# A change to a kernel

A Trainium2 kernel in Tile for eight cores. Each change is traced through the code before it is run; then its result is given, and at the end why.

## The inputs

The reference program's inputs, by name, type and shape, before any split over the cores:

~~~text
x: bfloat16 [2708, 128]
adj: bfloat16 [2708, 2708]
L0_gnn_Wq: bfloat16 [128, 128]
L0_gnn_bq: bfloat16 [128]
L0_gnn_Wk: bfloat16 [128, 128]
L0_gnn_bk: bfloat16 [128]
L0_gnn_Wv: bfloat16 [128, 128]
L0_gnn_bv: bfloat16 [128]
L0_gnn_Ws: bfloat16 [128, 128]
L0_gnn_bs: bfloat16 [128]
L0_gnn_Wb: bfloat16 [384, 1]
L1_gnn_msg_w: bfloat16 [128, 256]
L1_gnn_msg_b: bfloat16 [128]
L1_gnn_upd_w: bfloat16 [128, 256]
L1_gnn_upd_b: bfloat16 [128]
L1_gnn_ln_w: bfloat16 [128]
L1_gnn_ln_b: bfloat16 [128]
~~~

## The kernel

This version passes the check below. Parts that the changes do not touch are left out, as marked.

~~~python
import numpy as np
import ml_dtypes
from concourse import mybir
import concourse.bass as bass
N = 2708
D = 128
NP = 8
R = 113
CS = 341
NT = NP * CS
NB = 11
G = NT // NB
GP = CS // NB
TT = 13
NPS = 5
SL = TT * 128
KT = [(0, 5), (5, 9), (9, 13)]
GRP = [([0], 0, 5, 636), ([1, 2], 5, 13, 1020)]
# ... lines 19 to 21 left out
Alu = mybir.AluOpType
Act = mybir.ActivationFunctionType
AX = mybir.AxisListType
F32 = mybir.dt.float32
F16 = mybir.dt.float16
BF = mybir.dt.bfloat16
I32 = mybir.dt.int32
U32 = mybir.dt.uint32
U16 = mybir.dt.uint16
def input_shard_spec():
    return {}
def _consts():
# ... lines 34 to 45 left out
    kk = np.concatenate([np.arange(b - a) for a, b in KT])
    f32[:, 88:101] = p[:, None] + 128 * kk[None, :]
# ... lines 48 to 52 left out
def pieces(a, b):
    return [(o, min(512, b - o)) for o in range(a, b, 512)]
def kernel(tc, ins, outs):
    nc = tc.nc
    V, S, P, PE, SY = nc.vector, nc.scalar, nc.gpsimd, nc.tensor, nc.sync
# ... lines 58 to 61 left out
    with tc.sbuf_pool(name="w", bufs=1) as w, tc.sbuf_pool(name="wk", bufs=2) as wk, \
            tc.psum_pool(name="ps", bufs=1) as ps:
        def psum(tag, shape, dt=F32, bufs=1):
            return ps.tile(shape, dt, name=tag, tag=tag, bufs=bufs)
# ... lines 66 to 69 left out
        xo = w.tile([128, 3, D], BF, name="xo")
        S.dma_start(out=bc[:], in_=db[:, :])
        P.memset(xs[64:96, 2, 512:1024], 0.0)
        P.memset(xo[96:128, :, :], 0.0)
        pid = SY.partition_id()
        SY.dma_start(out=adjt[0][0:R, 0:N], in_=adj[bass.DynSlice(pid, R, 24), :])
        SY.dma_start(out=adjt[1][0:R, 0:N], in_=adj[bass.DynSlice(pid + 8, R, 24), :])
# ... lines 77 to 83 left out
        for t in range(3):
            n = R if t < 2 else 112
            SY.dma_start(out=xo[0:n, t, :], in_=x[bass.DynSlice(pid + 8 * t, n, 24), :])
        SY.dma_start(out=xo[112:113, 2, :], in_=x[bass.DynSlice(lastrow, 1), :])
        Wq = w.tile([128, 2, D], BF, name="Wqs")
        Wk = w.tile([128, D], BF, name="Wk")
        Wv = w.tile([128, D], BF, name="Wv")
        brow = w.tile([1, 5, D], BF, name="brow")
# ... lines 92 to 94 left out
        for k, nm in enumerate(["L0_gnn_bq", "L0_gnn_bs"]):
            SY.dma_start(out=brow[0:1, k, :], in_=ins[nm][:].rearrange("(o f) -> o f", o=1))
        bkc16 = w.tile([128, 1], BF, name="bkc16")
        SY.dma_start(out=bkc16[:], in_=ins["L0_gnn_bk"][:].rearrange("(f o) -> f o", o=1))
        SY.dma_start(out=Wv[:], in_=ins["L0_gnn_Wv"][:, :])
        SY.dma_start(out=brow[0:1, 2, :], in_=ins["L0_gnn_bv"][:].rearrange("(o f) -> o f", o=1))
        Wb3 = w.tile([128, 3, D], BF, name="Wb3")
        SY.dma_start(out=Wb3[:], in_=ins["L0_gnn_Wb"][:, :].rearrange("(k f) o -> (o k) f", k=3).partition_broadcast(128))
        mw = w.tile([128, 256], BF, name="mw")
        uw = w.tile([128, 256], BF, name="uw")
        SY.dma_start(out=mw[:], in_=ins["L1_gnn_msg_w"][:, :])
        SY.dma_start(out=uw[:], in_=ins["L1_gnn_upd_w"][:, :])
        for k, nm in ((3, "L1_gnn_msg_b"), (4, "L1_gnn_upd_b")):
            SY.dma_start(out=brow[0:1, k, :], in_=ins[nm][:].rearrange("(o f) -> o f", o=1))
        lnw = w.tile([128, 2, D], BF, name="lnw")
        SY.dma_start(out=lnw[:, 0, :], in_=ins["L1_gnn_ln_w"][:].partition_broadcast(128))
        SY.dma_start(out=lnw[:, 1, :], in_=ins["L1_gnn_ln_b"][:].partition_broadcast(128))
        pidc = w.tile([128, 1], F32, name="pidc")
        SY.dma_start(out=pidc[:], in_=did[bass.DynSlice(pid, 1), :].rearrange("a b -> (a b)").partition_broadcast(128))
        ident = bc[:, 0:128]
# ... lines 115 to 124 left out
        shf = fc[:, 115:203].bitcast(I32).rearrange("p (t b) -> p t b", b=NB)
        dum = w.tile([128, 512], BF, name="dum")
        V.memset(dum[:], 0.0)
        sm = ps.tile([128, 512], F32, name="sm")
        pk = ps.tile([128, 512], F32, name="pk")
        pk2 = ps.tile([128, 512], F32, name="pk2")
        pdum = psum("pf", [128, 512], F32, NPS)
        for _ in range(13):
            PE.matmul(pdum[:], dum[:, 0:128], dum[:], start=True, stop=True)
        S.preload_act_table_set("natural_log_exp_and_others")
        for t in range(3):
            V.memset(adjt[t][:, N:NT], 0.0)
        capt = w.tile([128, G], F16, name="capt")
        V.memset(capt[:], CAP - 40.0)
        magic = w.tile([128, 2], F32, name="magic")
        V.memset(magic[:, 0:1], MAGIC)
        V.memset(magic[:, 1:2], -MAGIC)
        onesb = w.tile([1, 128], BF, name="onesb")
        V.memset(onesb[:], 1.0)
        iE0 = w.tile([128, 640], F16, name="iE0")
        P.iota(iE0[:], [[1, 640]], base=0, channel_multiplier=0, allow_small_or_imprecise_dtypes=True)
        iE = w.tile([128, 640], F16, name="iE")
        V.tensor_scalar(iE[:], iE0[:], 0.5, None, Alu.add)
        xT = w.tile([128, NP, CS], BF, name="xT")
        P.memset(xT[:, :, 339:341], 0.0)
# ... lines 150 to 161 stand in the diff
        for t in range(3):
            E = (KT[t][1] - KT[t][0]) * 128
            P.memset(st[t][:, E:E + 1], 1.0)
        wsb = [w.tile([128, G + 1], F16, name=f"wsb{t}") for t in range(3)]
        R2 = [w.tile([128, G + 1], F16, name=f"R2{t}") for t in range(3)]
        for t in range(3):
            P.memset(wsb[t][:, 0:1], 0.0)
            P.memset(R2[t][:, 0:1], 0.0)
        sid = w.tile([128, NB + 1, 128], F16, name="sid")
        for b in range(NB):
            V.tensor_scalar(sid[:, b, :], ident, float(2048 + 2 ** b if b else 2048), None, Alu.mult)
        V.tensor_copy(sid[:, NB, :], ident)
        halfr = w.tile([1, 128 + G], F16, name="halfr")
# ... lines 175 to 184 stand in the diff
            pt = psum("pf", [128, 2, 512], BF, NPS)
            for q in range(2):
                for ct in range(3):
                    n = 128 if ct < 2 else 83
                    PE.transpose(pt[:, q, ct * 128:ct * 128 + n], xs[0:n, ct, (q0 + q) * 128:(q0 + q + 1) * 128],
                                 ident[0:n, 0:n])
            (S.copy if q0 < 4 else V.tensor_copy)(xT[:, q0:q0 + 2, 0:339], pt[:, :, 0:339])
        ST = w.tile([128, SL], F16, name="ST")
        Sm = w.tile([128, TT, 128], BF, name="Sm")
        idxw = w.tile([128, TT * 8], U16, name="idxw")
        Gs = w.tile([128, TT], F32, name="Gs")
        V2 = w.tile([128, TT], F32, name="V2")
        bs = w.tile([128, TT], F32, name="bs")
        ro = w.tile([128, TT, 2], F32, name="ro")
        tot = w.tile([128, 3], F16, name="tot")
        offs = w.tile([128, 3, 3], F32, name="offs")
        R1 = [w.tile([128, 512], F16, name=f"R1{t}") for t in range(3)]
        mask = [w.tile([128, NT], BF, name=f"mask{t}") for t in range(3)]
        def pkv(t):
            return pk2[:, 0:G] if t == 2 else pk[:, t * 256:t * 256 + G]
        clt = [w.tile([128, 640], F16, name=f"cl{t}") for t in range(3)]
        def masks(t):
            V.tensor_scalar(mask[t][0:R, :], adjt[t][0:R, :], 0.0, None, Alu.not_equal)
        def words(t, a=0, b=NB + 2):
            mv = mask[t][0:R, :].rearrange("p (c q) -> p q c", q=8)
            for i in range(a, b):
                if i == 0:
                    PE.matmul(pkv(t), halfr[0:1, 0:128], halfr[0:1, 128:128 + G], start=True, stop=False)
                else:
                    PE.matmul(pkv(t), sid[0:R, i - 1, :], mv[:, :, (i - 1) % NB::NB], start=False, stop=(i == NB + 1))
        def counts(t):
            mf = wk.tile([128, G], F32, name="mf")
            S.activation(mf[:], pkv(t), Act.Identity, bias=magic[:, 0:1], scale=1.0 / 2048)
            with nc.allow_low_precision(reason="counts are integers, exact up to the slot capacity"):
                S.activation(R2[t][:, 1:G + 1], mf[:], Act.Identity, bias=magic[:, 1:2], accum_out=tot[:, t:t + 1])
            P.tensor_scalar(offs[:, t, 2:3], tot[:, t:t + 1], 0.5, None, Alu.mult)
        def prefix(t):
            PE.matmul(sm[:, 2 * t:2 * t + 1], tri, tot[:, t:t + 1], start=True, stop=True)
            PE.matmul(sm[:, 2 * t + 1:2 * t + 2], tri1, tot[:, t:t + 1], start=True, stop=True)
            V.tensor_scalar(offs[:, t, 0:2], sm[:, 2 * t:2 * t + 2], CAP, -CAP, Alu.min, Alu.max)
            P.tensor_copy(R1[t][:, 0:1], offs[:, t, 0:1])
            P.tensor_copy(R3[:, t, 1:2], offs[:, t, 0:1])
        def dist(t):
            k0, k1 = KT[t]
            E = (k1 - k0) * 128
            cl = clt[t]
            S.activation(cl[:, 0:E], iE[:, 0:E], Act.Abs, bias=offs[:, t, 1:2])
        def select(t):
            k0, k1 = KT[t]
            E = (k1 - k0) * 128
            V.tensor_tensor_scan(R1[t][:, 1:G], capt[:, 0:G - 1], R2[t][:, 1:G], offs[:, t, 0:1], Alu.min, Alu.add)
            V.tensor_scalar(ST[:, k0 * 128:k1 * 128], clt[t][:, 0:E], offs[:, t, 2:3], None, Alu.is_lt)
        def starts(t):
            E = (KT[t][1] - KT[t][0]) * 128
            P.tensor_scalar(st[t][:, 0:E], iE0[:, 0:E], offs[:, t, 0:1], None, Alu.is_equal)
        def diffs(t):
            V.scalar_tensor_tensor(wsb[t][:, 1:G + 1], pkv(t), 1.0 / 2048, R2[t][:, 1:G + 1], Alu.mult, Alu.subtract)
            V.tensor_tensor(R1[t][:, G:2 * G], wsb[t][:, 1:G + 1], wsb[t][:, 0:G], Alu.subtract)
        def fetch(t, a, b):
            for k in range(a, b):
                lh = ST[:, k * 128:(k + 1) * 128]
                pf = psum("pf", [128, 512], F32, NPS)
                PE.matmul(pf[:, 0:2 * G], lh, R1[t][:, 0:2 * G], start=True, stop=False)
                PE.matmul(pf[:, G:2 * G], lh, R2[t][:, 0:G], start=False, stop=True)
                sg = wk.tile([128, G], BF, name="sg", bufs=3)
                S.activation(sg[:], pf[:, 0:G], Act.Sign, bias=ebias[:, k:k + 1], scale=-1.0,
                             accum_out=Gs[:, k:k + 1])
                jk = wk.tile([128, G], BF, name="jk")
                V.scalar_tensor_tensor(jk[:], sg[:], 1.0, pf[:, G:2 * G], Alu.add, Alu.mult,
                                       accum_out=V2[:, k:k + 1])
        def rowof(t):
            k0, k1 = KT[t]
            for k in range(k0, k1):
                PE.matmul(sm[:, 8 + 2 * k:10 + 2 * k], ST[:, k * 128:(k + 1) * 128], R3[:, t, :], start=True, stop=True)
            V.tensor_copy(ro[:, k0:k1, :], sm[:, 8 + 2 * k0:8 + 2 * k1].rearrange("p (t c) -> p t c", c=2))
        def decode(grp):
            tiles, k0, k1, gn = grp
            T = k1 - k0
            sl = slice(k0, k1)
            Vi = wk.tile([128, 8], I32, name="Vi")
            V.tensor_scalar(Vi[:, 0:T], V2[:, sl], 1024.0, 1023.5, Alu.mult, Alu.add)
            kin = wk.tile([128, 8], F32, name="kin")
            V.tensor_tensor(kin[:, 0:T], ecol[:, sl], ro[:, sl, 1], Alu.subtract)
            yield
            cx = wk.tile([128, 8], I32, name="cx")
            V.tensor_scalar(cx[:, 0:T], Vi[:, 0:T], 11, None, Alu.arith_shift_right)
            bits = wk.tile([128, 8, NB], I32, name="bits")
            V.tensor_tensor(bits[:, 0:T, :], Vi[:, 0:T].unsqueeze(2).to_broadcast([128, T, NB]),
                            shf[:, 0:T, :], Alu.logical_shift_right)
            yield
            V.tensor_scalar(bits[:, 0:T, :], bits[:, 0:T, :], 1, None, Alu.bitwise_and)
            V.tensor_tensor(kin[:, 0:T], kin[:, 0:T], cx[:, 0:T], Alu.subtract)
            yield
            cb_ = wk.tile([128, 8, NB], F32, name="cb_")
            V.tensor_tensor_scan(cb_[:, 0:T, :].rearrange("p t b -> p (t b)"), nfirst[:, 0:T * NB],
                                 bits[:, 0:T, :].rearrange("p t b -> p (t b)"), 0.0, Alu.mult, Alu.add)
            yield
            V.tensor_tensor(cb_[:, 0:T, :], cb_[:, 0:T, :], kin[:, 0:T].unsqueeze(2).to_broadcast([128, T, NB]),
                            Alu.is_le)
            yield
            V.tensor_reduce(bs[:, sl], cb_[:, 0:T, :], AX.X, Alu.add)
            yield
            jf = wk.tile([128, 8], F16, name="jf")
            V.scalar_tensor_tensor(jf[:, 0:T], Gs[:, sl], NB * 0.5, bs[:, sl], Alu.mult, Alu.add)
            yield
            rw = wk.tile([128, 8, 8], F16, name="rw")
            V.tensor_tensor(rw[:, 0:T, :], jf[:, 0:T].unsqueeze(2).to_broadcast([128, T, 8]),
                            blk.unsqueeze(1).to_broadcast([128, T, 8]), Alu.mult)
            yield
            pw = sm[:, 40 + k0 * 8:40 + k1 * 8]
            PE.matmul(pw[:, 0:T * 8], wrapm, rw[:, 0:T, :].rearrange("p t q -> p (t q)"), start=True, stop=True)
            V.tensor_scalar(idxw[:, k0 * 8:k1 * 8], pw[:, 0:T * 8], float(NB * (G - 2) // 2), float(NT - 1),
                            Alu.add, Alu.min)
        def gather(grp, table):
            tiles, k0, k1, gn = grp
            P.indirect_copy(xe[:, k0 * 128:k0 * 128 + gn, :], table[:].rearrange("p q (c o) -> p (q c) o", o=1),
                            idxw[:, k0 * 8:k1 * 8], True)
        P.tensor_copy(R3[:, :, 0], rid.to_broadcast([128, 3]))
        Qs = w.tile([128, SL], F16, name="Qs")
# ... lines 304 to 310 stand in the diff
                PE.transpose(pt[:, t * 128:(t + 1) * 128], xo[:, t, :], ident)
            S.copy(xoT[:].rearrange("p t f -> p (t f)"), pt[:, 0:384])
        def queries():
            for a, dst in ((0, qs), (1, xr)):
                pq = psum("pf", [128, 4, 128], F32, NPS)
                PE.matmul(pq[:, 0:3, :], onesb[:], brow[0:1, a:a + 1, :].to_broadcast([1, 3, D]), start=True, stop=False)
                for t in range(3):
                    PE.matmul(pq[:, t, :], xoT[:, t, :], Wq[:, a, :], start=False, stop=(t == 2))
# ... lines 319 to 328 stand in the diff
            for t in tiles:
                a, b = KT[t]
                for (o, n) in pieces(a * 128, b * 128):
                    pq = psum("pf", [128, 512], F32, NPS)
                    PE.matmul(pq[:, 0:n], qs[:, t, :], ST[:, o:o + n], start=True, stop=True)
                    S.copy(Qs[:, o:o + n], pq[:, 0:n])
        M, E = 96, 640
        brk = w.tile([M, E], F32, name="brk")
        def breaks():
            for (o, n) in pieces(0, E):
                pb = psum("pf", [128, 512], F32, NPS)
                mm = []
                for t in range(3):
                    Et = (KT[t][1] - KT[t][0]) * 128
                    f1 = min(o + n, Et)
                    if f1 > o:
                        mm.append((mkw[:, 68 - 32 * t:68 - 32 * t + M], st[t][:, o:f1], slice(0, f1 - o)))
                    r0 = max(o, E - Et)
                    lo, m = E - o - n + 1, o + n - r0
                    mm.append((mkw[:, 64 - 32 * t:64 - 32 * t + M], st[t][:, lo:lo + m][:, ::-1], slice(r0 - o, n)))
                for i, (lh, rh, sl) in enumerate(mm):
                    PE.matmul(pb[0:M, sl], lh, rh, start=(i == 0), stop=(i == len(mm) - 1))
                S.copy(brk[:, o:o + n], pb[0:M, 0:n])
        def onehot(grp):
            tiles, k0, k1, gn = grp
            for k in range(k0, k1, 4):
                m = min(4, k1 - k)
                pt = psum("pf", [128, 8, 128], F16, NPS)
                for j in range(m):
                    PE.transpose(pt[:, j, :], ST[:, (k + j) * 128:(k + j + 1) * 128], sid[:, NB, :])
                S.copy(Sm[:, k:k + m, :], pt[:, 0:m, :])
        bkc = w.tile([128, 1], F32, name="bkc")
        P.tensor_copy(bkc[:], bkc16[:])
        w13 = w.tile([128, D], F32, name="w13")
        w23 = w.tile([128, D], F32, name="w23")
# ... lines 364 to 371 stand in the diff
            V.tensor_tensor(xx[:], xo[:], xr[:], Alu.add)
        x1 = w.tile([128, 3, D], F32, name="x1")
        x1b = w.tile([128, 3, D], BF, name="x1b")
        SC = float(1.0 / np.sqrt(32.0))
        mv0 = w.tile([128, 3, 2], F32, name="mv0")
        rs0 = w.tile([128, 3], F32, name="rs0")
        xeT = xe[:].rearrange("p e o -> p (e o)")
        pr = w.tile([128, SL], BF, name="pr")
        fb = w.tile([M, E], F32, name="fb")
# ... lines 381 to 388 stand in the diff
            for (o, n) in pieces(grp[1] * 128, grp[2] * 128):
                pkk = psum("pf", [128, 512], F32, NPS)
                PE.matmul(pkk[:, 0:n], Wk[:], xeT[:, o:o + n], start=True, stop=True)
                V.scalar_tensor_tensor(pr[:, o:o + n], pkk[:, 0:n], bkc[:], Qs[:, o:o + n], Alu.add, Alu.mult)
        def values(k0, k1):
            for k in range(k0, k1, 4):
                m = min(4, k1 - k)
                pvp = psum("pf", [128, 512], F32, NPS)
                for j in range(m):
                    PE.matmul(pvp[:, j * 128:(j + 1) * 128].rearrange("p (c h) -> p c h", h=4), onesb[:], bvT,
                              start=(j == 0), stop=False)
# ... lines 400 to 406 stand in the diff
                pl = psum("pf", [128, 512], F32, NPS)
                mm = []
                for t in range(3):
                    s0, Et = KT[t][0] * 128, (KT[t][1] - KT[t][0]) * 128
                    f1 = min(o + n, Et)
                    if f1 > o:
                        mm.append((bow[:, 68 - 32 * t:68 - 32 * t + M], pr[:, s0 + o:s0 + f1], slice(0, f1 - o)))
                    r0 = max(o, E - Et)
                    lo, m = E - o - n, o + n - r0
                    mm.append((bow[:, 64 - 32 * t:64 - 32 * t + M], pr[:, s0 + lo:s0 + lo + m][:, ::-1], slice(r0 - o, n)))
# ... lines 417 to 436 stand in the diff
            for t in range(3):
# ... lines 438 to 469 stand in the diff
            st6 = w.tile([128, 3, 6], F32, name="st6")
            for t in range(3):
                V.scalar_tensor_tensor(y[:, t, :], y[:, t, :], z[:, t:t + 1], xx[:, t, :], Alu.mult, Alu.add)
            for t in range(3):
                V.bn_stats(st6[:, t, :], y[:, t, :])
            for t in range(3):
                V.bn_aggr(mv0[:, t, :], st6[:, t, :])
            S.activation(rs0[:], mv0[:, :, 1], Act.Ln, bias=epsc[:])
            S.activation(rs0[:], rs0[:], Act.Exp, scale=-0.5)
            for t in range(3):
# ... lines 480 to 488 stand in the diff
        def edgepos():
            gi = w.tile([128, TT], I32, name="gi")
            V.tensor_scalar(gi[:], Gs[:], 0.5, float(G // 2 - 1), Alu.mult, Alu.add)
            pj = w.tile([128, TT], I32, name="pj")
            V.tensor_scalar(pj[:], gi[:], 1058.0, None, Alu.mult)
            yield
            V.tensor_scalar(pj[:], pj[:], 15, None, Alu.arith_shift_right)
            cj = w.tile([128, TT], F32, name="cj")
            V.scalar_tensor_tensor(cj[:], pj[:], -float(GP), gi[:], Alu.mult, Alu.add)
            yield
            V.scalar_tensor_tensor(cj[:], cj[:], float(NB), bs[:], Alu.mult, Alu.add)
            V.scalar_tensor_tensor(cj[:], cj[:], 8.0, pj[:], Alu.mult, Alu.add)
            yield
            V.tensor_scalar(cj[:], cj[:], float(N - 1), None, Alu.min)
            ir = w.tile([128, TT], F32, name="ir")
            V.tensor_scalar(ir[:], ro[:, :, 0], 24.0, pidc[:], Alu.mult, Alu.add)
            yield
            for t in range(3):
                a, b = KT[t]
                V.tensor_scalar(ir[:, a:b], ir[:, a:b], float(8 * t - 24), 0.0, Alu.add, Alu.max)
            V.tensor_scalar(ir[:], ir[:], float(N - 1), None, Alu.min)
            yield
            V.scalar_tensor_tensor(fi[:], ir[:], float(N), cj[:], Alu.mult, Alu.add)
        ae = w.tile([128, TT], BF, name="ae")
        def indirect():
            for k in range(TT):
                P.indirect_dma_start(out=ae[:, k:k + 1], out_offset=None,
                                     in_=adj[:, :].rearrange("a b -> (a b)").rearrange("(a o) -> a o", o=1),
                                     in_offset=bass.IndirectOffsetOnAxis(ap=fi[:, k:k + 1], axis=0))
        Sa = w.tile([128, TT, 128], BF, name="Sa")
        aef = w.tile([128, TT], F32, name="aef")
        def wsum():
            for (_, k0, k1, gn) in GRP:
# ... lines 522 to 538 stand in the diff
                PE.matmul(pmb[:, t * 128:(t + 1) * 128], onesb[:], brow[0:1, 3, :], start=False, stop=True)
            S.copy(ss[:].rearrange("p t f -> p (t f)"), pmb[:, 0:384])
# ... lines 541 to 561 stand in the diff
                phs.append(ph)
# ... lines 563 to 599 stand in the diff
            nt = t1 - t0
            with tc.collective(replica_groups=[list(range(8))], shared_outs=[ev[:, t0:t1]], sems=1) as cc:
                (recv,) = cc.sems
                cc.remote_dma_broadcast_einops(ev[:, t0:t1], yo[0:R, t0:t1], remote_sem=recv, repeat="R p t f -> S p t R f")
                cc.wait_inc(recv, 16, acquire=[ev[:, t0:t1]])
            SY.dma_start(out=out[0:2688, :].rearrange("(r t q) c -> r t (q c)", t=3, q=8)[:, t0:t1, :],
                         in_=ev[0:112, t0:t1].rearrange("p t q f -> p t (q f)"))
            a = 2688 + 8 * t0
            n = min(2688 + 8 * t1, N) - a
            SY.dma_start(out=out[a:a + n, :].rearrange("(o a) c -> o (a c)", o=1),
                         in_=ev[112:113, t0:t1].rearrange("p t q f -> p (t q f)")[:, 0:n * D])
        ET = mybir.EngineType
        with tc.manual_schedule(engines={ET.PE, ET.DVE, ET.Activation, ET.Pool}):
            masks(0)
            words(0)
            counts(0)
            masks(1)
            words(1, 0, 7)
            prefix(0)
            words(1, 7)
            dist(0)
            masks(2)
            counts(1)
            diffs(0)
            select(0)
            words(2, 0, 7)
# ... lines 626 to 638 left out
            diffs(2)
            fetch(0, 3, 4)
            select(2)
            fetch(0, 4, 5)
            rowof(0)
            for q0 in range(0, NP, 2):
                table(q0)
            dA = decode(GRP[0])
            next(dA)
            for k in range(5, 9):
                fetch(1, k, k + 1)
                next(dA)
            rowof(1)
            for k in range(9, 12):
                fetch(2, k, k + 1)
                next(dA)
            for _ in dA:
                pass
            gather(GRP[0], xT)
            fetch(2, 12, 13)
            rowof(2)
            own()
            queries()
            qedge(GRP[0])
            warm(2)
# ... lines 664 to 704 stand in the diff
~~~

## The check

Each version is built for the chip and then run in the instruction-level simulator with its race detector on. The run must end, and the outputs must be finite and agree with the reference within bounds. A version can fail by a data race, a semaphore race, a deadlock, NaN or inf, wrong values, a read of memory that it has not written, or a refusal by the build. The simulator fills memory that was never written with NaN and refuses most reads of bytes that still belong to an earlier tile. Tile gives a tile its slot at its first write; tiles of one tag take their slots in the order in which the code first writes them, while other ready work may be reordered; a deadlock over slots is found when the kernel is built.

## Change 1, to the kernel above

~~~diff
--- before.py
+++ after.py
@@ -150,12 +150,12 @@
         xe = w.tile([128, SL, 1], BF, name="xe")
         for (_, k0, k1, gn) in GRP:
             P.memset(xe[:, k0 * 128 + gn:k1 * 128, :], 0.0)
-        mhalf = w.tile([128, 2], F32, name="mhalf")
+        mhalf = w.tile([128, 3], F32, name="mhalf")
         P.memset(mhalf[:], -0.5)
         epsc = w.tile([128, 1], F32, name="epsc")
         P.memset(epsc[:], 1e-5)
-        x1oT = w.tile([128, CS], BF, name="x1oT")
-        P.memset(x1oT[:, 339:341], 0.0)
+        x1oT = w.tile([64, CS, 2], BF, name="x1oT")
+        P.memset(x1oT[:, 339:341, :], 0.0)
         x1c = w.tile([128, 3, 128], BF, name="x1c")
         P.memset(x1c[:, :, R:128], 0.0)
         st = [w.tile([128, 648], BF, name=f"st{t}") for t in range(3)]
@@ -175,10 +175,13 @@
         P.memset(halfr[0:1, 0:128], -1023.5)
         P.memset(halfr[0:1, 128:128 + G], 1.0)
         R3 = w.tile([128, 3, 2], F16, name="R3")
+        idx2 = w.tile([128, 57], U16, name="idx2")
+        V.memset(idx2[:], 0.0)
         idf = w.tile([128, 96], F32, name="idf")
         V.tensor_copy(idf[:], ident[:, 0:96])
-        def warm(n):
-            pd = psum("pf", [128, 512], F32, NPS)
+        def warm(n, pd=None):
+            if pd is None:
+                pd = psum("pf", [128, 512], F32, NPS)
             for _ in range(n):
                 PE.matmul(pd[:], dum[:, 0:128], dum[:], start=True, stop=True)
         def table(q0):
@@ -304,7 +307,7 @@
         xoT = w.tile([128, 3, 128], BF, name="xoT")
         qs = w.tile([128, 3, D], F16, name="qs")
         xr = w.tile([128, 3, D], F32, name="xr")
-        wT = w.tile([128, 4, D], BF, name="wT")
+        wT = w.tile([128, 5, D], BF, name="wT")
         def own():
             pt = psum("pf", [128, 1024], BF, NPS)
             for t in range(3):
@@ -319,10 +322,11 @@
                 S.copy(dst[:], pq[:, 0:3, :])
         def weights():
             pt = psum("pf", [128, 1024], BF, NPS)
-            for k in range(4):
-                src = (mw if k < 2 else uw)[:, (k % 2) * 128:(k % 2) * 128 + 128]
-                PE.transpose(pt[:, k * 128:(k + 1) * 128], src, ident)
-            S.copy(wT[:].rearrange("p t f -> p (t f)"), pt[:, 0:512])
+            for i, src in enumerate((mw[:, 0:128], uw[:, 0:128], uw[:, 128:256])):
+                PE.transpose(pt[:, i * 128:(i + 1) * 128], src, ident)
+            for f in range(2):
+                PE.transpose(pt[:, (3 + f) * 128:(4 + f) * 128], mwd[:, f, :], ident)
+            S.copy(wT[:].rearrange("p t f -> p (t f)"), pt[:, 0:640])
         Qs = w.tile([128, SL], F16, name="Qs")
         def qedge(grp):
             tiles, k0, k1, gn = grp
@@ -364,8 +368,24 @@
         zx = w.tile([128, 3], F32, name="zx")
         xx = w.tile([128, 3, D], F32, name="xx")
         P.tensor_tensor(w13[:], Wb3[:, 0, :], Wb3[:, 2, :], Alu.add)
+        wvm = w.tile([128, 2, D], F32, name="wvm")
+        wvz = w.tile([128, 4], BF, name="wvz")
+        bvz = w.tile([1, 4], BF, name="bvz")
+        w13h = w13[:].rearrange("p (c h) -> p h c", h=4)
+        P.tensor_tensor(wvm[:, 0, :].rearrange("p (h c) -> p h c", h=4), Wv[:].rearrange("p (h c) -> p h c", h=4),
+                        w13h, Alu.mult)
+        P.tensor_tensor(wvm[0:1, 1, :].rearrange("p (h c) -> p h c", h=4),
+                        brow[0:1, 2, :].rearrange("p (h c) -> p h c", h=4), w13h[0:1], Alu.mult)
         P.tensor_tensor(w23[:], Wb3[:, 1, :], Wb3[:, 2, :], Alu.subtract)
         jk2 = w.tile([128, 3, D], F32, name="jk2")
+        mwd = w.tile([128, 2, 128], BF, name="mwd")
+        for f in range(2):
+            P.tensor_copy(mwd[:, f, :].rearrange("p (r c) -> p r c", r=2),
+                          mw[:, 128 + 64 * f:192 + 64 * f].unsqueeze(1).to_broadcast([128, 2, 64]))
+        def vz():
+            with nc.allow_low_precision(reason="bf16 weights of the gate"):
+                V.tensor_reduce(wvz[:], wvm[:, 0, :].rearrange("p (h c) -> p h c", h=4), AX.X, Alu.add)
+                V.tensor_reduce(bvz[:], wvm[0:1, 1, :].rearrange("p (h c) -> p h c", h=4), AX.X, Alu.add)
         def xrdot():
             for t in range(3):
                 V.scalar_tensor_tensor(jk2[:, t, :], xr[:, t, :], 1.0, w23[:], Alu.mult, Alu.mult, accum_out=zx[:, t:t + 1])
@@ -381,8 +401,8 @@
         fr = w.tile([M, E], F32, name="fr")
         ls = w.tile([128, TT, 4], F32, name="ls")
         d1 = w.tile([128, TT, 4], F32, name="d1")
-        Vs = w.tile([128, TT, 128], BF, name="Vs")
-        pv = w.tile([128, TT, 132], BF, name="pv")
+        Vs = w.tile([128, TT, 132], BF, name="Vs")
+        pv = w.tile([128, TT, 136], BF, name="pv")
         WvT = Wv[:].rearrange("f (h c) -> f c h", h=4)
         bvT = brow[0:1, 2, :].rearrange("o (h c) -> o c h", h=4)
         def product(grp):
@@ -400,7 +420,14 @@
                 for j in range(m):
                     PE.matmul(pvp[:, j * 128:(j + 1) * 128].rearrange("p (c h) -> p c h", h=4),
                               xeT[:, (k + j) * 128:(k + j + 1) * 128], WvT, start=False, stop=(j == m - 1))
-                S.copy(Vs[:, k:k + m, :], pvp[:, 0:m * 128].rearrange("p (k f) -> p k f", f=128))
+                S.copy(Vs[:, k:k + m, 0:128], pvp[:, 0:m * 128].rearrange("p (k f) -> p k f", f=128))
+        def gates():
+            zc = sm[:, 224:224 + 4 * TT]
+            PE.matmul(zc.rearrange("p (k h) -> p k h", h=4), onesb[:], bvz[:].unsqueeze(1).to_broadcast([1, TT, 4]),
+                      start=True, stop=False)
+            for k in range(TT):
+                PE.matmul(zc[:, 4 * k:4 * k + 4], xeT[:, k * 128:(k + 1) * 128], wvz[:], start=False, stop=(k == TT - 1))
+            S.copy(Vs[:, :, 128:132], zc.rearrange("p (k h) -> p k h", h=4))
         def logits():
             prev = BIG
             for (o, n) in pieces(0, E):
@@ -417,20 +444,19 @@
                 for i, (lh, rh, sl) in enumerate(mm):
                     PE.matmul(pl[0:M, sl], lh, rh, start=(i == 0), stop=(i == len(mm) - 1))
                 V.tensor_tensor_scan(fb[:, o:o + n], brk[:, o:o + n], pl[0:M, 0:n], prev, Alu.add, Alu.max)
+                S.copy(fr[:, E - o - n:E - o], fb[:, o:o + n][:, ::-1])
                 prev = fb[:, o + n - 1:o + n]
             for k in range(TT):
                 PE.matmul(sm[:, 160 + 4 * k:164 + 4 * k], pr[:, k * 128:(k + 1) * 128], bow[:, 68:72], start=True, stop=True)
             S.copy(ls[:], sm[:, 160:160 + 4 * TT].rearrange("p (t h) -> p t h", h=4))
         def maxima():
-            S.copy(fr[:], fb[:, ::-1])
             pmf = psum("pf", [128, 512], F32, NPS)
             pmr = psum("pf", [128, 512], F32, NPS)
             vf = pmf[:, 0:5 * M].rearrange("p (k c) -> p k c", c=M)
             vr = pmr[:, 0:5 * M].rearrange("p (k c) -> p k c", c=M)
             for k in range(5):
                 PE.transpose(vf[:, k, :], fb[:, k * 128:(k + 1) * 128], idf[0:M, 0:M])
-            for k in range(5):
-                PE.transpose(vr[:, k, :], fr[:, k * 128:(k + 1) * 128], idf[0:M, 0:M])
+                PE.transpose(vr[:, 4 - k, :], fr[:, (4 - k) * 128:(5 - k) * 128], idf[0:M, 0:M])
             for t in range(3):
                 a, b = KT[t]
                 V.tensor_tensor(d1[:, a:b, :], ls[:, a:b, :], vf[:, 0:b - a, 32 * t:32 * t + 4], Alu.subtract)
@@ -438,32 +464,32 @@
                 a, b = KT[t]
                 V.tensor_tensor(ls[:, a:b, :], ls[:, a:b, :], vr[:, 0:b - a, 32 * t + 4:32 * t + 8], Alu.subtract)
             V.tensor_tensor(d1[:], d1[:], ls[:], Alu.min)
-            S.activation(pv[:, :, 128:132], d1[:], Act.Exp, scale=SC)
+            S.activation(pv[:, :, 132:136], d1[:], Act.Exp, scale=SC)
         def attend():
             for t in range(3):
                 a, b = KT[t]
-                V.tensor_tensor(pv[:, a:b, 0:128].rearrange("p k (c h) -> p k c h", h=4),
+                V.tensor_tensor(pv[:, a:b, 0:132].rearrange("p k (c h) -> p k c h", h=4),
                                 Vs[:, a:b, :].rearrange("p k (c h) -> p k c h", h=4),
-                                pv[:, a:b, 128:132].unsqueeze(2).to_broadcast([128, b - a, 32, 4]), Alu.mult)
+                                pv[:, a:b, 132:136].unsqueeze(2).to_broadcast([128, b - a, 33, 4]), Alu.mult)
                 for k in range(a, b):
-                    PE.matmul(pk[:, t * 132:t * 132 + 132], Sm[:, k, :], pv[:, k, :], start=(k == a), stop=(k == b - 1))
+                    PE.matmul(pk[:, t * 136:t * 136 + 136], Sm[:, k, :], pv[:, k, :], start=(k == a), stop=(k == b - 1))
         def update0():
-            pav = pk[:, 0:396].rearrange("p (t f) -> p t f", f=132)
+            pav = pk[:, 0:408].rearrange("p (t f) -> p t f", f=136)
             den = w.tile([128, 3, 4], F32, name="den")
-            V.tensor_scalar(den[:], pav[:, :, 128:132], 1e-30, None, Alu.max)
+            V.tensor_scalar(den[:], pav[:, :, 132:136], 1e-30, None, Alu.max)
             V.reciprocal(den[:], den[:])
             ob = w.tile([128, 3, D], F32, name="ob")
-            V.tensor_tensor(ob[:].rearrange("p t (c h) -> p t c h", h=4),
-                            pav[:, :, 0:128].rearrange("p t (c h) -> p t c h", h=4),
-                            den[:].unsqueeze(2).to_broadcast([128, 3, 32, 4]), Alu.mult)
+            zz = w.tile([128, 3, 4], F32, name="zz")
+            V.tensor_tensor(zz[:], pav[:, :, 128:132], den[:], Alu.mult)
             z = w.tile([128, 3], F32, name="z")
-            jk = w.tile([128, 3, D], F32, name="jk3")
-            for t in range(3):
-                V.scalar_tensor_tensor(jk[:, t, :], ob[:, t, :], 1.0, w13[:], Alu.mult, Alu.mult, accum_out=z[:, t:t + 1])
+            V.tensor_reduce(z[:], zz[:], AX.X, Alu.add)
             V.tensor_tensor(z[:], z[:], zx[:], Alu.add)
             V.tensor_scalar(z[:], z[:], 80.0, None, Alu.min)
             S.activation(z[:], z[:], Act.Exp)
             y = w.tile([128, 3, D], F32, name="y")
+            V.tensor_tensor(ob[:].rearrange("p t (c h) -> p t c h", h=4),
+                            pav[:, :, 0:128].rearrange("p t (c h) -> p t c h", h=4),
+                            den[:].unsqueeze(2).to_broadcast([128, 3, 32, 4]), Alu.mult)
             V.tensor_tensor(y[:], ob[:], xr[:], Alu.subtract)
             V.tensor_scalar(z[:], z[:], 1.0, None, Alu.add)
             V.reciprocal(z[:], z[:])
@@ -480,9 +506,11 @@
                 V.tensor_scalar(x1b[:, t, :], y[:, t, :], mv0[:, t, 0:1], rs0[:, t:t + 1], Alu.subtract, Alu.mult)
             pt = psum("pf", [128, 1024], BF, NPS)
             for t in range(3):
-                PE.transpose(pt[:, t * 128:(t + 1) * 128], x1b[:, t, :], ident)
-            S.copy(x1oT[:, 0:339].rearrange("p (r t) -> p t r", t=3),
-                   pt[:, 0:384].rearrange("p (t r) -> p t r", r=128)[:, :, 0:R])
+                for f in range(2):
+                    PE.transpose(pt[0:64, (3 * f + t) * 128:(3 * f + t + 1) * 128], x1b[:, t, f * 64:f * 64 + 64], ident)
+            for f in range(2):
+                (S.copy, V.tensor_copy)[f](x1oT[:, 0:339, f].rearrange("p (r t) -> p t r", t=3),
+                       pt[0:64, f * 384:f * 384 + 384].rearrange("p (t r) -> p t r", r=128)[:, :, 0:R])
             for t in range(3):
                 V.tensor_scalar(x1[:, t, :], y[:, t, :], mv0[:, t, 0:1], rs0[:, t:t + 1], Alu.subtract, Alu.mult)
         fi = w.tile([128, TT], U32, name="fi")
@@ -522,17 +550,31 @@
                 V.tensor_copy(aef[:, k0:k1], ae[:, k0:k1])
                 for k in range(k0, k1):
                     V.tensor_scalar(Sa[:, k, :], Sm[:, k, :], aef[:, k:k + 1], None, Alu.mult)
-        x1T = w.tile([128, NP, CS], BF, name="x1T")
+        x1T = w.tile([128, NP, CS * 2], BF, name="x1T")
         def exchange():
-            with tc.collective(replica_groups=[list(range(8))], shared_outs=[x1T[:]], sems=1) as cc:
+            with tc.collective(replica_groups=[list(range(8))], shared_outs=[x1T[0:64]], sems=1) as cc:
                 (recv,) = cc.sems
-                cc.remote_dma_broadcast_einops(x1T[:], x1oT[:], remote_sem=recv, repeat="R p f -> S p R f")
-                cc.wait_inc(recv, 16, acquire=[x1T[:]])
+                cc.remote_dma_broadcast_einops(x1T[0:64], x1oT[:].rearrange("p c f -> p (c f)"), remote_sem=recv,
+                                               repeat="R p f -> S p R f")
+                cc.wait_inc(recv, 16, acquire=[x1T[0:64]])
+        xg = w.tile([128, 899, 1], U32, name="xg")
+        def lists():
+            V.tensor_copy(idx2[0:64, 0:56], idxw[0:64, 0:56])
+            V.tensor_copy(idx2[64:128, 0:48], idxw[64:128, 56:104])
+        def doubled():
+            V.tensor_copy(x1T[64:128, 0:6, :], x1T[0:64, 0:6, :])
+            S.copy(x1T[64:128, 6:8, :], x1T[0:64, 6:8, :])
+        def regather():
+            P.indirect_copy(xg[:], x1T[:].rearrange("p q c -> p (q c)").bitcast(U32).rearrange("p (c o) -> p c o", o=1),
+                            idx2[:], True)
         ss = w.tile([128, 3, D], F16, name="ss")
         yo = w.tile([128, 3, D], BF, name="yo")
         x1p = w.tile([128, 3, D], F32, name="x1p")
         def own1():
-            V.tensor_copy(x1c[:, :, 0:R], x1oT[:, 0:339].rearrange("p (r t) -> p t r", t=3))
+            pt = psum("pf", [128, 1024], BF, NPS)
+            for t in range(3):
+                PE.transpose(pt[:, t * 128:(t + 1) * 128], x1b[:, t, :], ident)
+            S.copy(x1c[:, :, 0:R], pt[:, 0:384].rearrange("p (t r) -> p t r", r=128)[:, :, 0:R])
             pmb = psum("pf", [128, 512], F32, NPS)
             for t in range(3):
                 PE.matmul(pmb[:, t * 128:(t + 1) * 128], x1c[:, t, :], wT[:, 0, :], start=True, stop=False)
@@ -541,21 +583,20 @@
             V.tensor_tensor(x1p[:], x1[:], lnw[:, 1:2, :].to_broadcast([128, 3, D]), Alu.add)
         mv1 = w.tile([128, 3, 2, 2], F32, name="mv1")
         rs1 = w.tile([128, 3, 2], F32, name="rs1")
-        def norm(h, nt, ts, c):
-            for i in range(nt):
-                st6 = wk.tile([128, 6], F32, name="st61")
-                V.bn_stats(st6[:], h[:, i, :])
-                V.bn_aggr(mv1[:, ts.start + i, c, :], st6[:])
-            tmp = wk.tile([128, 2], F32, name="ve")
-            V.tensor_scalar(tmp[:, 0:nt], mv1[:, ts, c, 1], 1e-5, None, Alu.add)
-            P.tensor_tensor(rs1[:, ts, c], tmp[:, 0:nt], mhalf[:, 0:nt], Alu.pow)
-        def layer1(grp):
-            tiles, k0, k1, gn = grp
-            nt, T = len(tiles), k1 - k0
-            s0, s1 = k0 * 128, k1 * 128
-            ts = slice(tiles[0], tiles[0] + nt)
-            g = wk.tile([128, 8, D], BF, name="g")
-            parts = [(t, o, n) for t in tiles for (o, n) in pieces(KT[t][0] * 128, KT[t][1] * 128)]
+        g = w.tile([128, TT, D], BF, name="g")
+        h = w.tile([128, 3, D], F32, name="h")
+        agt = w.tile([128, 3, D], BF, name="agt")
+        parts = [(t, o, n) for t in range(3) for (o, n) in pieces(KT[t][0] * 128, KT[t][1] * 128)]
+        def norm(tiles, c):
+            st6 = wk.tile([128, 3, 6], F32, name="st61")
+            ts = slice(tiles[0], tiles[-1] + 1)
+            for t in tiles:
+                V.bn_stats(st6[:, t, :], h[:, t, :])
+            for t in tiles:
+                V.bn_aggr(mv1[:, t, c, :], st6[:, t, :])
+            V.tensor_scalar(rs1[:, ts, c], mv1[:, ts, c, 1], 1e-5, None, Alu.add)
+            P.tensor_tensor(rs1[:, ts, c], rs1[:, ts, c], mhalf[:, ts], Alu.pow)
+        def sender():
             phs = []
             for (t, o, n) in parts:
                 ph = psum("pf", [128, 512], F32, NPS)
@@ -563,37 +604,40 @@
                 for j, k in enumerate(range(o // 128, (o + n) // 128)):
                     PE.matmul(ph[:, j * 128:j * 128 + 128], ST[:, k * 128:(k + 1) * 128], ss[:, t, :],
                               start=(j == 0), stop=False)
-            yield
+            pu = psum("pf", [128, 512], F32, NPS)
+            PE.matmul(pu[:, 0:384].rearrange("p (t f) -> p t f", f=128), onesb[:],
+                      brow[0:1, 4:5, :].to_broadcast([1, 3, D]), start=True, stop=False)
+            for t in range(3):
+                PE.matmul(pu[:, t * 128:(t + 1) * 128], x1c[:, t, :], wT[:, 1, :], start=False, stop=False)
+            return phs, pu
+        def messages(phs):
+            xgv = xg[:].rearrange("p e o -> p (e o)").bitcast(BF).rearrange("p (e f) -> p e f", f=2)
             for (t, o, n), ph in zip(parts, phs):
                 for j, k in enumerate(range(o // 128, (o + n) // 128)):
-                    PE.matmul(ph[:, j * 128:j * 128 + 128], xeT[:, k * 128:(k + 1) * 128], wT[:, 1, :],
-                              start=False, stop=(j == n // 128 - 1))
-                S.activation(g[:].rearrange("p t f -> p (t f)")[:, o - s0:o - s0 + n], ph[:, 0:n], Act.Gelu)
-            h = wk.tile([128, 2, D], F32, name="h")
-            pu = psum("pf", [128, 512], F32, NPS)
-            PE.matmul(pu[:, 0:nt * 128].rearrange("p (t f) -> p t f", f=128), onesb[:],
-                      brow[0:1, 4:5, :].to_broadcast([1, nt, D]), start=True, stop=False)
-            for i, t in enumerate(tiles):
-                PE.matmul(pu[:, i * 128:(i + 1) * 128], x1c[:, t, :], wT[:, 2, :], start=False, stop=False)
-            for i, t in enumerate(tiles):
+                    q, kk = (slice(0, 64), k) if k < 7 else (slice(64, 128), k - 7)
+                    for f in range(2):
+                        PE.matmul(ph[:, j * 128:j * 128 + 128], xgv[q, kk * 128:(kk + 1) * 128, f], wT[q, 3 + f, :],
+                                  start=False, stop=(f == 1 and j == n // 128 - 1))
+                S.activation(g[:].rearrange("p t f -> p (t f)")[:, o:o + n], ph[:, 0:n], Act.Gelu)
+        def aggregate(tiles, pu):
+            for t in tiles:
                 a, b = KT[t]
-                pg = psum("pf", [128, 512], F32, NPS)
                 for k in range(a, b):
-                    PE.matmul(pg[:, 0:128], g[:, k - k0, :], Sa[:, k, :], start=(k == a), stop=(k == b - 1))
-                ag = wk.tile([128, 128], BF, name="ag")
-                V.tensor_copy(ag[:], pg[:, 0:128])
-                PE.matmul(pu[:, i * 128:(i + 1) * 128], ag[:], wT[:, 3, :], start=False, stop=(i == nt - 1))
-            S.activation(h[:, 0:nt, :], pu[:, 0:nt * 128].rearrange("p (t f) -> p t f", f=128), Act.Gelu)
-            yield
-            V.tensor_tensor(h[:, 0:nt, :], h[:, 0:nt, :], x1[:, ts, :], Alu.add)
-            norm(h, nt, ts, 0)
-            for i, t in enumerate(tiles):
-                V.scalar_tensor_tensor(h[:, i, :], h[:, i, :], mv1[:, t, 0, 0:1], lnw[:, 0, :], Alu.subtract, Alu.mult)
-            for i, t in enumerate(tiles):
-                V.scalar_tensor_tensor(h[:, i, :], h[:, i, :], rs1[:, t, 0:1], x1p[:, t, :], Alu.mult, Alu.add)
-            norm(h, nt, ts, 1)
-            for i, t in enumerate(tiles):
-                V.tensor_scalar(yo[:, t, :], h[:, i, :], mv1[:, t, 1, 0:1], rs1[:, t, 1:2], Alu.subtract, Alu.mult)
+                    PE.matmul(pk2[:, t * 128:t * 128 + 128], g[:, k, :], Sa[:, k, :], start=(k == a), stop=(k == b - 1))
+                V.tensor_copy(agt[:, t, :], pk2[:, t * 128:t * 128 + 128])
+                PE.matmul(pu[:, t * 128:(t + 1) * 128], agt[:, t, :], wT[:, 2, :], start=False, stop=(t == 2))
+        def tail(tiles, pu):
+            ts = slice(tiles[0], tiles[-1] + 1)
+            S.activation(h[:, ts, :], pu[:, tiles[0] * 128:tiles[-1] * 128 + 128].rearrange("p (t f) -> p t f", f=128), Act.Gelu)
+            V.tensor_tensor(h[:, ts, :], h[:, ts, :], x1[:, ts, :], Alu.add)
+            norm(tiles, 0)
+            for t in tiles:
+                V.scalar_tensor_tensor(h[:, t, :], h[:, t, :], mv1[:, t, 0, 0:1], lnw[:, 0, :], Alu.subtract, Alu.mult)
+            for t in tiles:
+                V.scalar_tensor_tensor(h[:, t, :], h[:, t, :], rs1[:, t, 0:1], x1p[:, t, :], Alu.mult, Alu.add)
+            norm(tiles, 1)
+            for t in tiles:
+                V.tensor_scalar(yo[:, t, :], h[:, t, :], mv1[:, t, 1, 0:1], rs1[:, t, 1:2], Alu.subtract, Alu.mult)
         ev = w.tile([R, 3, NP, D], BF, name="ev")
         def finish(grp):
             t0, t1 = grp[0][0], grp[0][-1] + 1
@@ -664,41 +708,37 @@
             for _ in decode(GRP[1]):
                 pass
             gather(GRP[1], xT)
+            product(GRP[0])
             ep = edgepos()
-            breaks()
-            onehot(GRP[0])
-            product(GRP[0])
             for _ in ep:
                 pass
             indirect()
+            vz()
+            xrdot()
+            breaks()
+            onehot(GRP[0])
             qedge(GRP[1])
             values(0, 5)
             onehot(GRP[1])
-            xrdot()
             product(GRP[1])
             logits()
+            gates()
             values(5, 13)
             warm(3)
             maxima()
             weights()
             warm(2)
+            lists()
             attend()
             update0()
+            exchange()
             own1()
-            exchange()
             wsum()
-            mA = layer1(GRP[0])
-            mB = layer1(GRP[1])
-            gather(GRP[1], x1T)
-            gather(GRP[0], x1T)
-            next(mB)
-            next(mA)
-            next(mB)
-            warm(4)
-            next(mA)
-            for _ in mB:
-                pass
-            finish(GRP[1])
-            for _ in mA:
-                pass
-            finish(GRP[0])
+            phs, pu = sender()
+            doubled()
+            regather()
+            warm(8, pk)
+            messages(phs)
+            aggregate([0, 1, 2], pu)
+            tail([0, 1, 2], pu)
+            finish(([0, 1, 2], 0, 0, 0))
~~~

### Trace

1. Hunks in order.
 - `mhalf` grows to [128,3]; `x1oT` becomes [64,341,2].
 - `idx2` U16 [128,57], set to zero; `warm` may take a PSUM tile.
 - `wT` has 5 blocks, and `weights` fills them from `mw`, `uw` and `mwd`.
 - `wvm`, `wvz`, `bvz`, `mwd`, `vz()` are added.
 - `Vs` gets 132 columns, `pv` 136; `gates()` uses `sm` columns 224:276.
 - `logits` writes `fr` piecewise; `maxima` merges its loops.
 - `attend`/`update0` use a 136 stride in `pk`; the gate comes from columns 128:132.
 - `x1oT` is filled from 64-row transposes; `x1T` is [128,8,682]; `lists`, `doubled`, `regather` and `xg` are added.
 - `own1` transposes `x1b` itself; `layer1` splits into `sender`, `messages`, `aggregate`, `tail`.
 - The schedule is reordered, with one `finish` for all three tiles.

2. Gate algebra. The old z was the sum over j=4c+h of `ob[j]*w13[j]`. `w13h` reads w13 at 4c+h, and `Wv` as (h c) reads 32h+c, the column that `WvT` places at 4c+h. So `wvz[h]` is the right folded weight. `bvz` folds `brow[0:1,2,:]` likewise. Both are written by `vz()`, ahead of `gates()`. Row 0 of `wvm[:,1,:]` is the only row written there and the only one read. The bf16 reductions stand inside `allow_low_precision`.

3. `gates` in `sm`. Does its group lose bits? The `start=True` matmul covers 13*4=52 columns, 224 to 275. The 13 following matmuls add to 4 columns each, the last at 272:276. The other printed `sm` users end at 212 and are complete one-matmul groups; none is written on PE between the first and last gate matmul. Clearing bits leaves their data. `xeT` is fully written: gathers plus the zeroed tails. It closes.

4. Attention. `pv[:, a:b, 0:132]` as (c h) has c=33, so column 128+h takes weight h. `pk` uses 3*136=408 columns. `pav[:,:,132:136]` is the denominator and 128:132 the gate numerator, so `zz` summed over h gives z. The DVE operands are one PSUM and one SBUF input. It closes.

5. `fr`. For o=0, n=512, `fr[128:640]` gets fb[511..0]; for o=512, n=128, `fr[0:128]` gets fb[639..512]. That equals the old full reversal. The merged loop transposes blocks 4 to 0 of `fr`, all written. It closes.

6. Weights. Old blocks were mw0, mw1, uw0, uw1. New blocks are mw0, uw0, uw1, then two doubled halves of mw1. `own1` uses 0, `sender` uses 1, `aggregate` uses 2: right. Row r*64+c of block 3+f holds feature 64f+c, for both r. Five bf16 blocks of 128 are 640 of 1024 columns.

7. Exchange layout. For f=0,1 and t=0..2, a [128,64] slice is transposed to `pt[0:64]`, columns (3f+t)*128, the last ending at 768. ACT and DVE both read that bank; Tile orders same-bank pairs of two engines. `x1oT[p, 3r+t, f]` holds feature 64f+p, and columns 339:341 are zeroed. After the exchange `x1T[0:64]` is whole. `doubled` fills partitions 64:128, cores 0 to 5 on DVE and 6 to 7 on ACT, before `regather`.

8. Indices. `x1T` as U32 has 8*341=2728 entries; `idxw` is capped at 2727. `idx2` columns 0:56 hold edge tiles 0 to 6 for the lower half; 48 columns hold tiles 7 to 12 above. 57*16=912 covers 899. The zeroed rest of `idx2` points to entry 0. All of `xg` is written. `messages` reads up to 896 below and 768 above. The four last positions of each old group are now really gathered; they are finite and weighted by `Sa`. It closes.

9. PSUM slots. `parts` is (0,0,512), (0,512,128), (1,640,512), (2,1152,512): four `ph`, plus `pu`, which fills NPS=5. Does anything ask for a sixth "pf" while they live? `warm(8, pk)` takes `pk`, `aggregate` takes `pk2`, and `doubled`, `regather`, `tail` take none. `own1`'s tiles are released by ACT copies placed earlier. No cycle appears.

10. `pu`: one start over 384 columns, then three x1c products, then three `agt` products, stop at t=2. `pk2` has a fresh group per t; a later start clears bits, not data, and the DVE read is ordered against PE. `h`, `rs1`, `mhalf[:, ts]` match three tiles. In `finish`, a=2688 and n=min(2712,2708)-2688=20. These close.

11. `messages` by hand. `q, kk = (slice(0, 64), k) if k < 7 else (slice(64, 128), k - 7)`.
 - Part 0, k=0..3: K=64 at partitions 0 to 63.
 - Part 1, k=4: the same half.
 - Part 2, o=640, k=5..8: k=5 and 6 at partitions 0 to 63, columns 0:256 of `ph`; k=7 and 8 at partitions 64 to 127, columns 256:512 of the same `ph`.
 - Part 3, k=9..12: the upper half throughout.

 Stationary and moving slices start on the same partition, so each operand pair is legal.

12. Is part 2 safe inside one bank? The order on PE is k=6 f=0, k=6 f=1, k=7 f=0, k=7 f=1, with nothing between them from another engine. The row tile follows the operands' start partition, so k=6 runs in rows 0 to 63 and k=7 in rows 64 to 127. The Trainium skill's TensorE page says that matmuls on distinct row groups run concurrently, starting about 4 ns apart. Its PSUM page says that different row tiles may not access one bank at the same time, that software must keep them apart, and that this raises `PSUM_COLLISION` at 4 or more fp32 columns. Each matmul here writes 128 columns on all 128 partitions of that one bank.

13. Does an order close it? Between two TensorE instructions Tile leaves queue order only, which is not enough across row tiles. No semaphore or other bank stands between k=6 and k=7. Different columns do not help, since the bank is what collides. The suspicion stands. The earlier 128-row `ST` by `ss` matmuls in this bank use all rows, so they overlap both halves' rows and are not the same case.

14. Other neighbours. Part 1 to part 2 stays in the lower half. Part 2 to part 3 changes bank within the upper half. Only the step from k=6 to k=7 mixes row tiles in a bank. Whether the check's detector sees that pair is not shown by the code.

15. Weighing. Dataflow, indices, slots and scales close. One fault is left: adjacent matmuls from row tiles 0 and 64 write the `ph` bank of part 2 with nothing ordering them. If it is seen, it is a PSUM bank conflict between two TensorE writes. A pass is possible if the check's detector does not see that pair. The forecast is a conflict on that bank.

Verdict before the run: it fails with a data race (chance of passing: 44 in 100).

### Result

The version failed with a data race.

~~~text
concourse.bass_interp.WorkerRaceCondition: Worker process crashed during simulation: 2 (exit code 1), 3 (exit code 1), 4 (exit code 1), 5 (exit code 1), 6 (exit code 1), 7 (exit code 1), 8 (exit code 1)
Worker 2 raised bass_rust.PsumBankConflict: PSUM bank conflict (core 1): PE WRITE(pf_934) and the earlier PE WRITE(pf_934) both use PSUM bank 6, partitions 0-31, and nothing orders them: the earlier instruction is PE instruction #624 and engine PE is only synchronized with PE instructions through #546. PSUM collision: two Tensor Engine matmuls from different row tiles (stationary operands at SBUF partitions 0 and 64, tiling mode 64x128) write the same PSUM bank quadrant (partitions 0-127 and 0-127) without ordering. The PE array runs different row tiles of one tiling mode concurrently; on trn2 [cut]
Prior Instruction I-975 :  PE Matmult out=[dt.float32@pf_934_set+128:[[512, 128], [1, 128]]] in=[dt.bfloat16@wT_262_set+512:[[640, 64], [1, 128]], dt.bfloat16@xg_298_set+1537:[[1798, 64], [2, 128]]] start_tensor_calc=False stop_tensor_calc=False tile_size=(64, 128) tile_position=(0, 0) ldweights=False  layer=timed_kernel
Current Instruction I-976 :  PE Matmult out=[dt.float32@pf_934_set+256:[[512, 128], [1, 128]]] in=[dt.bfloat16@wT_262_set+41344:[[640, 64], [1, 128]], dt.bfloat16@xg_298_set+115072:[[1798, 64], [2, 128]]] start_tensor_calc=False stop_tensor_calc=False tile_size=(64, 128) tile_position=(64, 0) ldweights=False  layer=timed_kernel
Prior Instruction Traceback:
File "kernel.py", line 741, in kernel
messages(phs)
File "kernel.py", line 619, in messages
PE.matmul(ph[:, j * 128:j * 128 + 128], xgv[q, kk * 128:(kk + 1) * 128, f], wT[q, 3 + f, :],
~~~

## Trying a fix

Steps 12 and 13 found it: I-975 is k=6, f=1 at `tile_position=(0, 0)`, and I-976 is k=7, f=0 at `(64, 0)`, both in `pf_934`. Splitting that part at edge tile 7 gives each half its own bank; `pk` is free to hold `pu`.

~~~diff
--- before.py
+++ after.py
@@ -587,5 +587,5 @@
         h = w.tile([128, 3, D], F32, name="h")
         agt = w.tile([128, 3, D], BF, name="agt")
-        parts = [(t, o, n) for t in range(3) for (o, n) in pieces(KT[t][0] * 128, KT[t][1] * 128)]
+        parts = [(t, o, n) for t, a, b in ((0, 0, 5), (1, 5, 7), (1, 7, 9), (2, 9, 13)) for (o, n) in pieces(a * 128, b * 128)]
         def norm(tiles, c):
             st6 = wk.tile([128, 3, 6], F32, name="st61")
@@ -605,5 +605,5 @@
                     PE.matmul(ph[:, j * 128:j * 128 + 128], ST[:, k * 128:(k + 1) * 128], ss[:, t, :],
                               start=(j == 0), stop=False)
-            pu = psum("pf", [128, 512], F32, NPS)
+            pu = pk
             PE.matmul(pu[:, 0:384].rearrange("p (t f) -> p t f", f=128), onesb[:],
                       brow[0:1, 4:5, :].to_broadcast([1, 3, D]), start=True, stop=False)
@@ -738,5 +738,5 @@
             doubled()
             regather()
-            warm(8, pk)
+            warm(8, pk2)
             messages(phs)
             aggregate([0, 1, 2], pu)
~~~

Each `ph` bank then takes message matmuls from one row tile only. Five `ph` tiles fill NPS=5, and `pu` in `pk` needs no sixth; `update0` has read `pk` before `sender`. `warm` must leave `pk` alone, and `pk2` is free until `aggregate` starts fresh groups there. The remaining risk is a later fault in `aggregate`, `tail` or `finish`, or wrong values, which the first stop hid. The printed arithmetic closes there, so a pass is likely. Chance of passing: 87 in 100.

The patched version passed the check.

The run confirms that the split and the move of `pu` to `pk` pass the check together; neither was tested alone, and the patched version was not run on a chip. It cures the fault: no `ph` bank now takes messages from both row tiles. The gathered halves and the single tail stay. Its cost is a fifth bank for the message products, with five Gelu activations in `messages` in place of four. No PSUM bank is added, since `pu` moves to `pk`.

## Why change 1 failed

The rule that decides the case is in the message and on the Trainium skill's PSUM page: two row tiles of one tiling mode may not write one bank × quadrant unordered. Before the change `layer1` made its message products with all 128 rows, so queue order was enough. A chip would be harmed: the page measured error 1004 for such pairs at four or more fp32 columns (this kernel on a chip: not run).

The trace in hindsight. The forecast was right. Steps 11 to 13 decided it, and they hold. Step 14's doubt, "Whether the check's detector sees that pair is not shown by the code", is settled: it does. Recounted for the failing version: four `ph` plus `pu` fill five slots; `sm` ends at 224+52=276; 57*16=912; 2708-2688=20. The dataflow that steps 2 to 10 close is supported by the patched version, which changes only the part table, the bank of `pu` and the bank that `warm` writes; values on a chip are not run.

To carry over. When a change splits matmul contractions over partition halves, list for each PSUM bank the start partitions of the operands that write it: different row tiles of one tiling mode that write the same bank × quadrant need a wait or an explicit drain between them, or separate banks, since PE queue order does not keep them apart.
